# A change to a kernel

A Trainium2 kernel in raw Bass. Each change is traced through the code before it is run; then its result is given, and at the end why.

## The inputs

From the reference program:

~~~python
kernel_name = 'mk_decoder_preln_d1_seqx_r8_5bf762'
~~~

The reference program's inputs, by name, type and shape:

~~~text
x: float32 [32, 128, 128]
ctx_1024: float32 [32, 128, 128]
fside_Bx16xSxS2_0: float32 [32, 16, 128, 128]
fside_SxS2_0: float32 [128, 128]
mask_BxS2_bf0: bool [32, 128]
L0_attn_Wq: float32 [128, 128]
L0_attn_Wk: float32 [128, 128]
L0_attn_Wv: float32 [128, 128]
L0_attn_Wf: float32 [128, 256]
L0_attn_g_norm_w: float32 [32]
L0_attn_Wo: float32 [128, 128]
L0_xattn_Wq: float32 [128, 128]
L0_xattn_bq: float32 [128]
L0_xattn_Wk: float32 [128, 128]
L0_xattn_bk: float32 [128]
L0_xattn_Wv: float32 [128, 128]
L0_xattn_bv: float32 [128]
L0_xattn_Wo: float32 [128, 128]
L0_xattn_bo: float32 [128]
L0_ffn_wi: float32 [512, 128]
L0_ffn_bi: float32 [512]
L0_ffn_wo: float32 [128, 512]
L0_ffn_bo: float32 [128]
L0_ffn_lora_A: float32 [8, 16, 128]
L0_ffn_lora_B: float32 [8, 512, 16]
L0_ffn_gate_w: float32 [8, 128]
L0_ffn_gate_b: float32 [8]
~~~

## The kernel

This version passes the check below. Parts that the changes do not touch are left out, as marked.

~~~python
import concourse.bass as bass
from concourse import mybir
from contextlib import ExitStack
B, T, D = 32, 128, 128
GH, GK, GM = 4, 32, 64
XH, XD = 16, 8
XG = 4
NI = XH // XG
F, E, R = 512, 8, 16
FC = F // 128
PAIRS = B // 2
GROUP = 4
GROUPS = B // GROUP
EPS = 1e-5
EXP_FLOOR = -87.33654
GATE_DIV = 8.0
def need(engine, semaphore, count):
    if isinstance(count, int) and count <= 0:
        return
    engine.wait_ge(semaphore, count)
def hold(engine, semaphore, count, passed):
    if isinstance(count, int) and count <= 0:
# ... lines 23 to 25 left out
def upto(count, most):
    return min(count, most) if isinstance(count, int) else count
def decoder(nc, x, ctx_in, fside, amask, kmask, g_wq, g_wk, g_wv, g_wf, g_norm, g_wo,
# ... lines 29 to 31 left out
    ALU, ACT, AX = mybir.AluOpType, mybir.ActivationFunctionType, mybir.AxisListType
    stack = ExitStack()
    with stack:
        def sb(name, shape, dt=fp32):
            return stack.enter_context(nc.sbuf_tensor(name, shape, dt))
        def sem(name):
            return stack.enter_context(nc.semaphore(name))
        X = sb("X", [128, B, D])
        ident = sb("ident", [128, 128])
        ones = sb("ones", [128, 128])
        minus_half = sb("minus_half", [128, 16])
        eps_tile = sb("eps_tile", [128, 16])
        stats = sb("stats", [128, GROUP, 6])
        meanvar = sb("meanvar", [128, GROUP, 2])
        vareps = sb("vareps", [128, GROUP])
        rstd = sb("rstd", [128, GROUP])
        g_wqkf = sb("g_wqkf", [128, 512])
        g_wv_sb = sb("g_wv_sb", [128, 128])
        g_wo_raw = sb("g_wo_raw", [128, 128])
        g_wo_sb = sb("g_wo_sb", [128, 128])
        g_norm_col = sb("g_norm_col", [128, 1])
# ... lines 53 to 59 stand in the diff
        bk_col = sb("bk_col", [128, 1])
        bv_col = sb("bv_col", [128, 1])
        bv_wide = sb("bv_wide", [128, 128])
        bo_row = sb("bo_row", [1, 128])
        x_bias = sb("x_bias", [128, 128])
        in_head = sb("in_head", [128, XH])
# ... lines 66 to 77 left out
        twos = sb("twos", [1, 128])
        f_bias = sb("f_bias", [128, 128])
        gb_sb = sb("gb_sb", [128, E])
        before = sb("before", [128, E, E])
# ... lines 82 to 94 left out
        def carve(shape):
            n = 1
            for k in shape[1:]:
                n *= k
            part = shared[:, at[0]:at[0] + n]
            at[0] += n
            assert at[0] <= SHARED
            names = "abcde"[:len(shape) - 1]
            if len(names) == 1:
                return part
            return part.rearrange(f"p ({' '.join(names)}) -> p {' '.join(names)}", **dict(zip(names, shape[1:])))
# ... lines 106 to 122 left out
        def bank(i):
            return banks[:, i, :]
        def setup_sync(sp):
            sp.dma_start(X[:, 0:XC, :], x_d[:, 0:XC, :]).then_inc(s_x[0], 16)
            for src, lo in ((g_wq, 0), (g_wk, 128), (g_wf, 256)):
                sp.dma_start(g_wqkf[:, lo:lo + src.shape[1]], src).then_inc(s_gw, 16)
            sp.dma_start(g_wv_sb[:], g_wv).then_inc(s_gw, 16)
            sp.dma_start(g_wo_raw[:], g_wo).then_inc(s_gw, 16)
            for h in range(GH):
                sp.dma_start(g_norm_col[GK * h:GK * h + GK, :], g_norm[:, None]).then_inc(s_gw, 16)
            for i, w in enumerate((x_wq, x_wk, x_wv, x_wo)):
                sp.dma_start(x_w_raw[:, i, :], w).then_inc(s_xw, 16)
            for dst, src in ((bq_raw, x_bq), (bk_col, x_bk), (bv_col, x_bv)):
                sp.dma_start(dst[:], src[:, None]).then_inc(s_xw, 16)
# ... lines 137 to 148 left out
            sp.dma_start(gb_sb[:], gate_b[None, :].broadcast_to([128, E])).then_inc(s_fw, 16)
            for c in range(1, 4):
                sp.dma_start(X[:, c * XC:(c + 1) * XC, :], x_d[:, c * XC:(c + 1) * XC, :]).then_inc(s_x[c], 16)
            sp.dma_start(kmask_sb[:], kmask.rearrange("b s -> (b s)")[None, :].broadcast_to([128, B * 128])).then_inc(s_km, 16)
# ... lines 153 to 158 left out
        def fill(pool, *tiles):
            for tile, value in tiles:
                pool_step(pool, nc.gpsimd.memset(tile[:], value))
        def keep(pool, m, op, base, pattern, per_partition, other=0.0):
            pool_step(pool, nc.gpsimd.affine_select(out=m[:], in_=m[:], compare_op=op, fill=other, base=base,
                                                    pattern=pattern, channel_multiplier=per_partition))
        def in_block(pool, m, heads, width):
            keep(pool, m, ALU.is_ge, 0, [[-width, heads]], 1)
            keep(pool, m, ALU.is_ge, width - 1, [[width, heads]], -1)
        def setup_identity(pool):
            fill(pool, (minus_half, -0.5), (eps_tile, EPS), (ident, 0.0))
            keep(pool, ident, ALU.not_equal, 0, [[-1, 128]], 1, other=1.0)
            pool.sem_inc(s_ident, 1)
        def setup_slot_masks(pool):
            fill(pool, (tri_centred, 1.0 / GATE_DIV), (head_mask, 1.0), (mask_a, -float(GK) ** -0.5), (mask_b, -1.0))
            for m in (tri_centred, mask_a, mask_b):
# ... lines 175 to 184 stand in the diff
        def turn_weights(pieces):
            for place, weight, unit in pieces:
                last = nc.tensor.transpose(place, weight, unit)
            last.then_inc(s_wT, 1)
        def setup_tensor_0(pe):
            pe.wait_ge(s_xw, XW)
            turn_weights((bank(6)[:, 128 * i:128 * i + 128], x_w_raw[:, i, :], ident[:]) for i in range(4))
        def setup_tensor_1(pe):
            pe.wait_ge(s_fw, FW)
            turn_weights((bank(7)[:, 128 * c:128 * c + 128], wi_raw[:, c, :], ident[:]) for c in range(FC))
            pe.wait_ge(s_wcopy, 1)
            turn_weights((bank(6)[:, 128 * c:128 * c + 128], wo_raw[:, c, :], ident[:]) for c in range(FC))
            turn_weights((bank(4)[:, 128 * c:128 * c + 128], lb_raw[:, c, :], ident[:]) for c in range(FC))
            turn_weights(((bank(5)[:, 0:128], la_raw[:], ident[:]), (bank(5)[:, 128:128 + E], gw_raw[:], ident[0:E, 0:E])))
        def setup_tensor_2(pe):
# ... lines 200 to 203 left out
            nc.tensor.matmul(bank(6)[:, 0:128], ones[0:1, :], bo_row[:], start=False, stop=True)
            for c in range(FC):
                nc.tensor.matmul(bank(6)[:, 128:256], bi_wide[:, c, :], woT[:, c, :], start=(c == 0), stop=False)
            nc.tensor.matmul(bank(6)[:, 128:256], twos[:], fbo_row[:], start=False, stop=True).then_inc(s_wT, 1)
        def setup_scalar_0(act):
            act.wait_ge(s_wT, 1)
            nc.scalar.copy(x_wT[:].rearrange("p i d -> p (i d)"), bank(6)).then_inc(s_wcopy, 1)
        def setup_scalar_1(act):
            act.wait_ge(s_wT, 2)
            nc.scalar.copy(wi_s[:, HIGH, :], bank(7)).then_inc(s_wcopy, 1)
            act.wait_ge(s_wT, 3)
            nc.scalar.copy(woT[:].rearrange("p i d -> p (i d)"), bank(6)).then_inc(s_wcopy, 1)
            act.wait_ge(s_wT, 4)
            nc.scalar.copy(lb_s[:, HIGH, :], bank(4)).then_inc(s_wcopy, 1)
            act.wait_ge(s_wT, 5)
            nc.scalar.copy(laT[:], bank(5)[:, 0:128])
            nc.scalar.copy(gwT[:], bank(5)[:, 128:128 + E]).then_inc(s_wcopy, 1)
        def setup_scalar_2(act):
            act.wait_ge(s_wT, 6)
            nc.scalar.copy(x_bias[:], bank(6)[:, 0:128])
            nc.scalar.copy(f_bias[:], bank(6)[:, 128:256]).then_inc(s_wcopy, 1)
        def setup_vector(dve):
            dve.wait_ge(s_const, 1)
            dve.wait_ge(s_gw, GW)
            nc.vector.tensor_scalar(g_wo_sb[:], g_wo_raw[:], g_norm_col[:], float(GK) ** 0.5, ALU.mult,
                                    ALU.mult).then_inc(s_dconst, 1)
            dve.wait_ge(s_xw, XW)
            nc.vector.tensor_reduce(k_mask[:], in_head[:].rearrange("p (i j) -> p j i", j=XG), AX.X, ALU.add)
            nc.vector.tensor_scalar(half_mask[:], amask_sb[:], 0.5, None, ALU.mult)
            nc.vector.tensor_scalar(bq_col[:], bq_raw[:], 0.5 * float(XD) ** -0.5, None, ALU.mult)
            nc.vector.tensor_scalar(bv_wide[:], ones[:], bv_col[:], None, ALU.mult).then_inc(s_dconst, 1)
            dve.wait_ge(s_fw, FW)
            nc.vector.tensor_scalar(neg_bi[:], bi_col[:], -1.0, None, ALU.mult)
            for c in range(FC):
                last = nc.vector.tensor_scalar(bi_wide[:, c, :], ones[:], bi_col[:, c:c + 1], None, ALU.mult)
            last.then_inc(s_dconst, 1)
            dve.wait_ge(s_wcopy, 2)
            nc.vector.tensor_tensor(wi_s[:, LOW, :], bank(7), wi_s[:, HIGH, :], ALU.subtract).then_inc(s_dconst, 1)
            dve.wait_ge(s_wcopy, 4)
            nc.vector.tensor_tensor(lb_s[:, LOW, :], bank(4), lb_s[:, HIGH, :], ALU.subtract).then_inc(s_dconst, 1)
# ... lines 244 to 252 stand in the diff
        Am = carve([128, 2 * GH, 128])
        lg = carve([128, 2 * GH, GM])
# ... lines 255 to 261 stand in the diff
        ss = carve([128, 2 * GH])
        rt = carve([128, 2 * GH])
        rr = carve([128, 2 * GH])
        on = carve([128, 2 * GH, GK])
        onT = carve([128, 2, 128])
        late = at[0]
        wk = carve([128, 2, 512])
        LS = carve([128, 2, 512])
        sg = carve([128, 2, 256])
# ... lines 271 to 277 stand in the diff
        def bc(ap, n):
            return ap[:, None, :].broadcast_to([128, n, ap.shape[1]])
        def inner(ap, n):
            return ap[:, :, None].broadcast_to([128, ap.shape[1], n])
        def gsa_tensor(pe, t, par, gate, turn, intra, mix, finish, ahead):
            def x_turned():
                need(pe, G["xn"], t + 1)
                need(pe, G["sT"], t - 1)
                need(pe, G["onT"], t - 3)
                for b in range(2):
                    last = nc.tensor.transpose(bank(2)[:, 128 * b:128 * b + 128], xn[:, b, :], ident[:])
                last.then_inc(G["xTp"], 1)
            def queries_keys_gates():
                need(pe, G["xT"], t + 1)
                need(pe, G["silu"], t)
                for b in range(2):
                    last = nc.tensor.matmul(bank(b), xT[:, par, b, :], g_wqkf[:], start=True, stop=True)
                last.then_inc(G["z"], 1)
            def decay_sums():
                p = t - 1
                need(pe, G["ls"], p + 1)
                need(pe, G["x1"], t - 4)
                need(pe, G["v"], p)
# ... lines 301 to 307 stand in the diff
            def qk_turned():
                p = t - 1
                need(pe, G["silu"], p + 1)
                need(pe, G["xT"], upto(t + 1, PAIRS))
                need(pe, G["onT"], t - 3)
                for w in range(2):
                    for b in range(2):
                        i = 2 * w + b
                        last = nc.tensor.transpose(bank(2)[:, 128 * i:128 * i + 128], qk[:, b, 128 * w:128 * w + 128], ident[:])
                last.then_inc(G["qkTp"], 1)
            def s_turned():
                p, q = t - 1, 1 - par
                need(pe, G["s"], p + 1)
                need(pe, G["qkT"], p + 1)
                for b in range(2):
                    for c in range(2):
                        i = 2 * b + c
                        last = nc.tensor.transpose(bank(2)[:, 128 * i:128 * i + 128], sp_[:, q, b, 128 * c:128 * c + 128], ident[:])
                last.then_inc(G["sTp"], 1)
# ... lines 327 to 343 stand in the diff
                p = t - 2
                need(pe, G["pp"], p + 1)
                need(pe, G["bm"], p)
                for b in range(2):
                    for c in range(2):
                        i = 2 * b + c
                        last = nc.tensor.transpose(bank(7)[:, 128 * i:128 * i + 128], pp[:, b, 128 * c:128 * c + 128], ident[:])
# ... lines 351 to 363 stand in the diff
                need(pe, G["bm"], p + 1)
# ... lines 365 to 371 stand in the diff
                need(pe, G["on"], t - 3)
                need(pe, G["sT"], upto(t - 1, PAIRS))
                for b in range(2):
                    last = nc.tensor.transpose(bank(2)[:, 128 * b:128 * b + 128],
                                               on[:, GH * b:GH * b + GH, :].rearrange("p h v -> p (h v)"), ident[:])
# ... lines 377 to 383 left out
            if intra:
# ... lines 385 to 389 left out
            if turn:
# ... lines 391 to 393 left out
            if intra:
                slot_logits()
            if turn:
                qk_turned()
            if gate:
                queries_keys_gates()
# ... lines 400 to 411 stand in the diff
                need(act, G["vp"], t - 1)
                nc.scalar.copy(xT[:, par, :, :], bank(2)[:, 0:256].rearrange("p (b t) -> p b t", b=2)).then_inc(G["xT"], 1)
            def absolutes():
                need(act, G["z"], t + 1)
                need(act, G["ls"], t)
                nc.scalar.activation(wk[:], banks[:, 0:2, :], ACT.Abs).then_inc(G["abs"], 1)
            def exps():
                need(act, G["abs"], t + 1)
                nc.scalar.activation(wk[:], wk[:], ACT.Exp, scale=-1.0).then_inc(G["exp1"], 1)
            def logs():
                need(act, G["exp1"], t + 1)
                nc.scalar.activation(wk[:], wk[:], ACT.Ln, bias=1.0).then_inc(G["ln"], 1)
            def sigmoids():
                p = t - 1
                need(act, G["ls"], p + 1)
                need(act, G["silu"], p)
                nc.scalar.activation(sg[:], LS[:, :, 0:256], ACT.Exp).then_inc(G["sig"], 1)
            def decays():
                p = t - 1
                need(act, G["ls"], p + 1)
                need(act, G["s"], p)
                nc.scalar.activation(dec[:], LS[:, :, 256:512], ACT.Exp, scale=1.0 / GATE_DIV).then_inc(G["dec"], 1)
            def decay_exps():
                p, q = t - 1, 1 - par
                need(act, G["csum"], p + 1)
# ... lines 437 to 444 stand in the diff
                need(act, G["o"], p - 1)
                nc.scalar.copy(vS[:, q, :, :], bank(3)[:, 0:256].rearrange("p (b v) -> p b v", b=2)).then_inc(G["v"], 1)
            def qk_turned():
# ... lines 448 to 450 left out
                nc.scalar.copy(qkT[:, q, :, :, :].rearrange("p w b t -> p (w b t)"), bank(2)).then_inc(G["qkT"], 1)
            def s_turned():
                p, q = t - 1, 1 - par
                need(act, G["sTp"], p + 1)
                need(act, G["b"], p - 1)
                nc.scalar.copy(spT[:, q, :, :, :].rearrange("p b c t -> p (b c t)"), bank(2)).then_inc(G["sT"], 1)
            def slot_exps():
                need(act, G["shift"], t - 1)
                nc.scalar.activation(lg[:], lg[:], ACT.Exp).then_inc(G["p"], 1)
            def weights_turned():
# ... lines 461 to 470 stand in the diff
                need(act, G["on"], p - 1)
                nc.scalar.copy(un[:, q, :], bank(6)[:, 0:256]).then_inc(G["un"], 1)
            def outputs_turned():
                p = t - 4
# ... lines 475 to 480 stand in the diff
                outputs_turned()
            if gate:
                x_turned()
            if turn:
# ... lines 485 to 487 left out
            if gate:
                absolutes()
            if intra:
# ... lines 491 to 498 stand in the diff
                logs()
            if intra:
# ... lines 501 to 522 stand in the diff
                need(dve, G["ln"], p + 1)
                need(dve, G["csum"], p)
                need(dve, G["dec"], p)
                nc.vector.scalar_tensor_tensor(LS[:].rearrange("p b n -> p (b n)"),
                                               banks[:, 0:2, :].rearrange("p b n -> p (b n)"), 0.0,
                                               wk[:].rearrange("p b n -> p (b n)"), ALU.min, ALU.subtract).then_inc(G["ls"], 1)
            def silu():
                p = t - 1
                need(dve, G["sig"], p + 1)
                need(dve, G["qkTp"], p)
                nc.vector.tensor_tensor(qk[:], banks[:, 0:2, 0:256], sg[:], ALU.mult).then_inc(G["silu"], 1)
            def slots():
                p, q = t - 1, 1 - par
                need(dve, G["eminus"], p + 1)
# ... lines 537 to 543 stand in the diff
                need(dve, G["a"], p + 1)
                need(dve, G["l"], p)
                nc.vector.tensor_tensor(Am[:], banks[:, 4:6, :].rearrange("p a (h t) -> p (a h) t", t=128),
                                        bc(mask_a[:], 2 * GH), ALU.mult).then_inc(G["am"], 1)
# ... lines 548 to 562 stand in the diff
                nc.vector.tensor_reduce(rs[:, q, :], lg[:], AX.X, ALU.add).then_inc(G["sum"], 1)
            def causal_mix():
                p = t - 3
                need(dve, G["b"], p + 1)
                need(dve, G["o"], p)
                nc.vector.tensor_tensor(Bm[:], banks[:, 6:8, :].rearrange("p a (h t) -> p (a h) t", t=128),
                                        bc(mask_b[:], 2 * GH), ALU.mult).then_inc(G["bm"], 1)
            def mean_squares():
# ... lines 571 to 573 left out
                nc.vector.scalar_tensor_tensor(rt[:], rs[:, q, :], GK * EPS, rs[:, q, :], ALU.mult, ALU.mult).then_inc(G["rt"], 1)
                need(dve, G["sq"], p + 1)
                nc.vector.tensor_reduce(ss[:], sq[:].rearrange("p (h v) -> p h v", v=GK), AX.X, ALU.add).then_inc(G["ss"], 1)
# ... lines 577 to 579 left out
            def outputs_normalised():
# ... lines 581 to 583 left out
                nc.vector.tensor_tensor(on[:], un[:, q, :].rearrange("p (h v) -> p h v", v=GK), inner(rr[:], GK),
                                        ALU.mult).then_inc(G["on"], 1)
            def add_to_stream():
                p = t - 4
                need(dve, G["y"], p + 1)
                x1 = X[:, bass.ds(2 * p, 2), :]
# ... lines 590 to 597 stand in the diff
                causal_attention()
            if turn:
                silu()
            if mix:
                causal_mix()
            if ahead:
                statistics()
            if intra:
                slot_logits()
                slot_maxima()
            if turn:
# ... lines 609 to 616 stand in the diff
                add_to_stream()
            if gate:
                log_sigmoid()
        def gsa_rstd(pool, p):
            need(pool, G["aggr"], 2 * (p + 1))
            need(pool, G["rstd"], p)
            nc.gpsimd.tensor_tensor(vareps[:, 0:2], meanvar[:, 0:2, 1], eps_tile[:, 0:2], ALU.add).then_inc(G["vareps"], 1)
# ... lines 624 to 637 stand in the diff
                need(pool, G["ss"], p)
                nc.gpsimd.tensor_tensor(sq[:], un[:, q, :], un[:, q, :], ALU.mult).then_inc(G["sq"], 1)
            def root():
                p = t - 3
                need(pool, G["rt2"], p + 1)
                need(pool, G["on"], p)
                nc.gpsimd.tensor_tensor(rr[:], rt[:], minus_half[:, 0:2 * GH], ALU.pow).then_inc(G["r"], 1)
            def slot_weights():
# ... lines 646 to 648 left out
                nc.gpsimd.tensor_tensor(pp[:].rearrange("p b m -> p (b m)"), lg[:].rearrange("p h m -> p (h m)"),
                                        Ep[:, q, :, :].rearrange("p b m -> p (b m)"), ALU.mult).then_inc(G["pp"], 1)
            def roots_ahead():
                gsa_rstd(pool, t + 1)
            if ahead:
                roots_ahead()
            if turn:
                heads_apart()
            if intra:
# ... lines 658 to 675 left out
        VPAD = XG * (32 + XD)
        vp = sb("c_vpad", [128, 2, NI * VPAD])
# ... lines 678 to 687 left out
        C = {n: sem("c_" + n) for n in (
            "stats", "aggr", "vareps", "rstd", "xn", "xbias", "Tp", "T", "qkp", "q", "k", "kbd", "cm", "fm",
# ... lines 690 to 693 left out
        def x_tensor(pe, m, q, norm, project, scores, attend, finish):
            n = 2 * m + q
            o = 1 - q
            def score(i):
# ... lines 698 to 700 left out
                rows = slice(32 * i, 32 * i + 32)
                nc.tensor.matmul(bank(SCORE_BANKS[i]), qx[rows, o, :], kbd[rows, o, :, :].rearrange("p j s -> p (j s)"),
                                 start=True, stop=True).then_inc(C["sc"], 1)
            def inputs_turned():
                need(pe, C["xn"], n + 3)
# ... lines 706 to 708 left out
                nc.tensor.transpose(bank(0)[:, 0:128], xn2[:], ident[:])
                nc.tensor.transpose(bank(0)[:, 128:256], ctxb[:, q, :], ident[:]).then_inc(C["Tp"], 1)
# ... lines 711 to 725 left out
            def reciprocals_turned():
# ... lines 727 to 730 left out
                nc.tensor.transpose(bank(0)[:, 0:128], rx[:].rearrange("p h d -> p (h d)"), ident[:]).then_inc(C["Rp"], 1)
            def weights_turned(i):
                need(pe, C["ex"], 4 * n + i + 1)
                if i == 1:
                    need(pe, C["ptA"], n)
                else:
                    need(pe, C["ptD"], 3 * n + max(0, i - 1))
                for j in range(XG):
                    last = nc.tensor.transpose(bank(2 + i % 2)[:, 128 * j:128 * j + 128], P[:, q, XG * i + j, :], ident[:])
                last.then_inc(C["pt"], 1)
            def mix(i, par):
                for j in range(XG):
                    last = nc.tensor.matmul(bank(7)[32 * i:32 * i + 32, 0:128],
                                            vp[:, par, VPAD * i + 32 * j:VPAD * i + 32 * j + 32],
# ... lines 745 to 755 left out
            if attend:
                weights_turned(0)
# ... lines 758 to 765 left out
            if attend:
                weights_turned(1)
# ... lines 768 to 775 left out
            if attend:
                weights_turned(2)
            if scores:
                score(3)
            if attend:
                mix_values(1)
                reciprocals_turned()
                weights_turned(3)
                mix_values(2)
        def x_scalar(act, m, q, norm, project, scores, attend, finish):
            n = 2 * m + q
            o = 1 - q
            def exps(batch, par, i):
                need(act, C["tt"], 4 * batch + i + 1)
                for h in range(XG * i, XG * i + XG):
                    last = nc.scalar.activation(P[:, par, h, :], P[:, par, h, :], ACT.Exp, bias=mn[:, par, h:h + 1], scale=-1.0,
                                                accum_out=rsx[:, par, h:h + 1])
                last.then_inc(C["ex"], 1)
            def inputs_turned():
# ... lines 795 to 797 left out
                nc.scalar.copy(cT[:, q, :], bank(0)[:, 128:256]).then_inc(C["T"], 1)
            def queries_keys():
                need(act, C["qkp"], n + 3)
                need(act, C["sc"], 4 * n + 4)
                nc.scalar.activation(qx[:, q, :], bank(0)[:, 0:128], ACT.Identity, bias=bq_col[:],
                                     scale=0.5 * float(XD) ** -0.5).then_inc(C["q"], 1)
                need(act, C["kbd"], n + 2)
                nc.scalar.activation(kx[:], bank(0)[:, 128:256], ACT.Identity, bias=bk_col[:]).then_inc(C["k"], 1)
            def reciprocals_turned():
                need(act, C["Rp"], n + 1)
                need(act, C["oT"], n)
                nc.scalar.copy(RT[:], bank(0)[:, 0:128]).then_inc(C["RT"], 1)
            def weights_turned():
                need(act, C["pt"], 4 * n + 4)
                need(act, C["pv"], 4 * n)
                nc.scalar.copy(PTs[:, 3, :], bank(3)).then_inc(C["ptA"], 1)
# ... lines 814 to 830 left out
        def x_vector(dve, m, q, norm, project, scores, attend, finish):
# ... lines 832 to 843 left out
            def statistics():
                need(dve, C["xn"], n + 3)
                need(dve, C["aggr"], n + 3)
                nc.vector.bn_stats(stats[:, 0, :], x_row(m, q, 3)).then_inc(C["stats"], 1)
            def aggregates():
                need(dve, C["vareps"], n + 3)
                hold(dve, C["stats"], n + 4, s_passed)
                nc.vector.bn_aggr(meanvar[:, 0, :], stats[:, 0, :]).then_inc(C["aggr"], 1)
            def normalise():
                need(dve, C["rstd"], n + 4)
                need(dve, C["Tp"], n + 3)
                nc.vector.tensor_scalar(xn2[:], x_row(m, q, 3), meanvar[:, 0, 0:1], rstd[:, 0:1],
                                        ALU.subtract, ALU.mult).then_inc(C["xn"], 1)
            def masks():
                need(dve, C["fm"], n + 2)
                km = kmask_sb[:, bass.ds((n + 2) * T, T)]
                nc.vector.scalar_tensor_tensor(cm[:], km, -3.0e38, half_mask[:], ALU.mult, ALU.add).then_inc(C["cm"], 1)
            def outputs():
# ... lines 862 to 864 left out
                nc.vector.tensor_tensor(oTs[:], bank(7)[:, 0:128], RT[:], ALU.mult).then_inc(C["oT"], 1)
            def weights_turned(i):
                need(dve, C["pt"], 4 * n + i + 1)
                need(dve, C["pv"], 4 * n - 3 + i)
                nc.vector.tensor_copy(PTs[:, i, :], bank(2 + i % 2)).then_inc(C["ptD"], 1)
# ... lines 870 to 872 left out
            def reciprocals_spread():
                need(dve, C["rc"], n + 1)
                need(dve, C["Rp"], n)
                nc.vector.tensor_copy(rx[:], inner(rc[:], XD)).then_inc(C["rx"], 1)
# ... lines 877 to 880 left out
            def values():
                need(dve, C["yv"], n + 2)
                need(dve, C["pv"], 4 * n)
                dst = vp[:, o, :].rearrange("p (i j w) -> p i j w", i=NI, j=XG)[:, :, :, 0:XD]
                nc.vector.tensor_copy(dst, bank(0)[:, 128:256].rearrange("p (i j d) -> p i j d", i=NI, j=XG)).then_inc(C["v"], 1)
# ... lines 886 to 914 left out
        def x_pool(pool, m, q, norm, project, scores, attend, finish):
# ... lines 916 to 919 left out
            def roots():
                need(pool, C["aggr"], n + 4)
                need(pool, C["rstd"], n + 3)
                nc.gpsimd.tensor_tensor(vareps[:, 0:1], meanvar[:, 0, 1:2], eps_tile[:, 0:1], ALU.add).then_inc(C["vareps"], 1)
                need(pool, C["vareps"], n + 4)
                need(pool, C["xn"], n + 3)
                nc.gpsimd.tensor_tensor(rstd[:, 0:1], vareps[:, 0:1], minus_half[:, 0:1], ALU.pow).then_inc(C["rstd"], 1)
            def biases():
# ... lines 928 to 930 left out
                nc.gpsimd.tensor_tensor(fm[:, q, :, :], fs[:, q, :, :], bc(cm[:], XH), ALU.add).then_inc(C["fm"], 1)
            def keys_apart():
                need(pool, C["k"], n + 3)
                need(pool, C["sc"], 4 * n + 4)
                nc.gpsimd.tensor_tensor(kbd[:, q, :, :], bc(kx[:], XG), inner(k_mask[:], 128), ALU.mult).then_inc(C["kbd"], 1)
# ... lines 936 to 948 left out
        def x_loads(sp):
            def load(m, q):
                n = 2 * m + q
                need(sp, C["Tp"], n - 1)
                sp.dma_start(ctxb[:, q, :], ctx_in[bass.ds(n, 1)].rearrange("o s d -> (o s) d")).then_inc(s_ctx[q], 16)
                need(sp, C["fm"], n - 1)
                bias = fside[bass.ds(n, 1)].rearrange("o h t s -> (o t) h s")
                for half in range(2):
                    rows = slice(64 * half, 64 * half + 64)
                    sp.dma_start(fs[rows, q, :, :], bias[rows, :, :]).then_inc(s_fs[q], 16)
# ... lines 959 to 991 left out
        def f_tensor(pe, m, q, norm, route, expert):
# ... lines 993 to 999 left out
            def logits():
# ... lines 1001 to 1005 left out
                last.then_inc(M["lg"], 1)
# ... lines 1007 to 1061 left out
        def f_scalar(act, m, q, norm, route, expert):
            t = 2 * m + q
            p = t - 1
            def relu(c):
                need(act, M["i1"], FC * p + c + 1)
                need(act, M["h"], FC * (p - 1) + c + 1)
                nc.scalar.activation(r1[:, c, :], bank(2 + c % 2), ACT.Relu, bias=bi_col[:, c:c + 1]).then_inc(M["r1"], 1)
            def x_turned():
                need(act, M["Tp"], t + 1)
                need(act, M["x_low"], t - 1)
                nc.scalar.copy(xT3[:, q, :], bank(1)).then_inc(M["xT"], 1)
            def x_high():
                need(act, M["xT"], t + 1)
                need(act, M["i1"], FC * (t - 1))
                nc.scalar.copy(xs[:, q, HIGH, :], xT3[:, q, :]).then_inc(M["x_high"], 1)
            def lora_inner():
                need(act, M["up"], t + 1)
                need(act, M["u_low"], t)
                nc.scalar.copy(uT[:], bank(1)).then_inc(M["uT"], 1)
                need(act, M["uT"], t + 1)
                need(act, M["um"], t)
                nc.scalar.copy(us[:, HIGH, :], uT[:]).then_inc(M["u_high"], 1)
            def gate_exps():
                need(act, M["sh"], t + 1)
                need(act, M["den"], t)
                nc.scalar.activation(ex[:], lgt[:], ACT.Exp).then_inc(M["ex"], 1)
# ... lines 1088 to 1101 left out
        def f_vector(dve, m, q, norm, route, expert):
# ... lines 1103 to 1110 left out
            def statistics():
                need(dve, M["aggr"], GROUP * (t + 1))
                src = x3(1)
                for b in range(GROUP):
                    nc.vector.bn_stats(stats[:, b, :], src[:, b, :]).then_inc(M["stats"], 1)
                need(dve, M["vareps"], t + 1)
                hold(dve, M["stats"], GROUP * (t + 2), s_passed)
                for b in range(GROUP):
                    nc.vector.bn_aggr(meanvar[:, b, :], stats[:, b, :]).then_inc(M["aggr"], 1)
            def normalise():
                need(dve, M["rstd"], t + 2)
                need(dve, M["Tp"], t + 1)
                src = x3(1)
                for b in range(GROUP):
                    last = nc.vector.tensor_scalar(xn3[:, b, :], src[:, b, :], meanvar[:, b, 0:1], rstd[:, b:b + 1],
                                                   ALU.subtract, ALU.mult)
                last.then_inc(M["xn"], 1)
# ... lines 1128 to 1131 left out
                step(nc.vector.tensor_reduce(rmx[:], lgt[:], AX.X, ALU.max), "mx")
# ... lines 1133 to 1146 left out
            def choices():
                need(dve, M["rank"], t + 1)
                need(dve, M["hp"], t)
                wide = inner(rank[:], R)
# ... lines 1151 to 1153 left out
                nc.vector.scalar_tensor_tensor(h1, wide, 1.0, h0, ALU.is_equal, ALU.subtract).then_inc(M["hot"], 1)
            def gates():
                step(nc.vector.tensor_scalar(top[:], rank[:], 2.0, None, ALU.is_lt), "top")
                step(nc.vector.tensor_tensor(top[:], top[:], ex[:].rearrange("p b e -> p (b e)"), ALU.mult), "et")
                nc.vector.tensor_reduce(num[:], top[:].rearrange("p (b e) -> p b e", e=E), AX.X, ALU.add).then_inc(M["num"], 1)
                step(nc.vector.tensor_reduce(den[:], ex[:], AX.X, ALU.add), "den")
# ... lines 1160 to 1162 left out
                need(dve, M["bias"], t - 1)
                nc.vector.tensor_tensor(vs[:, q, :], num[:], rden[:], ALU.mult).then_inc(M["vs"], 1)
            def chosen_inner():
# ... lines 1166 to 1168 left out
                for w in range(2):
                    for part in (HIGH, LOW):
                        last = nc.vector.tensor_tensor(um[:, q, w, part, :], bank(5 + w), us[:, part, :], ALU.mult)
# ... lines 1172 to 1177 left out
            def add_to_stream():
# ... lines 1179 to 1182 left out
                for b in range(GROUP):
                    last = nc.vector.scalar_tensor_tensor(y3[:, o, b, :], bank(7)[:, 128 * b:128 * b + 128], vs[:, o, b:b + 1],
                                                          old[:, b, :], ALU.mult, ALU.add)
# ... lines 1186 to 1202 left out
            if norm:
                normalise()
# ... lines 1205 to 1208 left out
        def f_pool(pool, m, q, norm, route, expert):
            t = 2 * m + q
            def roots():
                need(pool, M["aggr"], GROUP * (t + 2))
                need(pool, M["rstd"], t + 1)
                nc.gpsimd.tensor_tensor(vareps[:], meanvar[:, :, 1], eps_tile[:, 0:GROUP], ALU.add).then_inc(M["vareps"], 1)
                need(pool, M["vareps"], t + 2)
                need(pool, M["xn"], t + 1)
                nc.gpsimd.tensor_tensor(rstd[:], vareps[:], minus_half[:, 0:GROUP], ALU.pow).then_inc(M["rstd"], 1)
            def x_low():
                need(pool, M["x_high"], t + 1)
                nc.gpsimd.tensor_tensor(xs[:, q, LOW, :], xT3[:, q, :], xs[:, q, HIGH, :], ALU.subtract).then_inc(M["x_low"], 1)
            def u_low():
                need(pool, M["u_high"], t + 1)
                nc.gpsimd.tensor_tensor(us[:, LOW, :], uT[:], us[:, HIGH, :], ALU.subtract).then_inc(M["u_low"], 1)
            def output_bias():
                need(pool, M["vs"], t + 1)
                need(pool, M["added"], t)
                nc.gpsimd.tensor_tensor(gated_bias[:], bc(f_bias[:], GROUP), inner(vs[:, q, :], 128), ALU.mult).then_inc(M["bias"], 1)
                need(pool, M["bias"], t + 1)
                x3 = X[:, bass.ds(GROUP * t, GROUP), :]
# ... lines 1230 to 1243 left out
        def f_stores(sp):
            for q in range(2):
                sp.sem_inc(s_out[q], 16)
            with sp.Fori(0, GROUPS // 2, 1) as m:
                for q in range(2):
                    g = 2 * m + q
                    sp.wait_ge(M["out"], g + 1)
                    sp.dma_start(out_d[:, bass.ds(GROUP * g, GROUP), :], y3[:, q, :, :]).then_inc(s_out[q], 16)
# ... lines 1252 to 1260 left out
        def _(pool):
# ... lines 1262 to 1274 left out
            pool.wait_ge(G["xn"], PAIRS)
# ... lines 1276 to 1289 left out
            pool.wait_ge(C["xn"], B)
# ... lines 1291 to 1299 left out
        @blk.scalar
        def _(act):
            gsa = lambda *a: gsa_scalar(act, *a)
# ... lines 1303 to 1308 stand in the diff
            setup_scalar_1(act)
            act.wait_ge(s_const, 1)
            gsa_peeled(gsa, 2)
# ... lines 1312 to 1342 left out
        def _(dve):
            gsa = lambda *a: gsa_vector(dve, *a)
            cross = lambda *a: x_vector(dve, *a)
# ... lines 1346 to 1352 stand in the diff
            setup_vector(dve)
            gsa_peeled(gsa, 2)
            dve.wait_ge(s_x[1], 16)
            gsa_peeled(gsa, 3)
# ... lines 1357 to 1363 left out
            dve.wait_ge(G["xn"], PAIRS)
# ... lines 1365 to 1378 left out
            dve.wait_ge(C["xn"], B)
# ... lines 1380 to 1391 left out
        def _(pe):
# ... lines 1393 to 1417 left out
            pe.wait_ge(G["lgts"], PAIRS)
# ... lines 1419 to 1457 left out
~~~

## The check

Each version is built for the chip and then run in the instruction-level simulator with its race detector on. The run must end, and the outputs must be finite and agree with the reference within bounds. A version can fail by a data race, a semaphore race, a deadlock, NaN or inf, wrong values, a read of memory that it has not written, or a refusal by the build. The simulator fills memory that was never written with NaN and refuses most reads of bytes that still belong to an earlier tile. The race detector takes semaphore waits and drains, with what follows from them, as order. Queue order serves between TensorE's matmuls and transposes, except in the row-tile case below; on another engine it does not order a compute instruction's write after an earlier compute instruction's read, whatever the distance. It also counts as data races, when nothing orders them, two engines on one PSUM bank and 32-partition quadrant, reads included; two matmuls from different row tiles of one tiling mode into one bank and quadrant; and two Pool instructions in which different Q7 cores both read or both write the same 16 partitions, the cores being counted from each operand's start partition. A wait on an engine's compute instruction covers its earlier compute instructions. Most reads of SBUF or PSUM bytes last written under another tensor's name are refused, padding included.

## Change 1, to the kernel above

~~~diff
--- before.py
+++ after.py
@@ -53,7 +53,8 @@
         mask_a = sb("mask_a", [128, 128])
         mask_b = sb("mask_b", [128, 128])
         tri_centred = sb("tri_centred", [128, 128])
-        head_mask = sb("head_mask", [128, GH])
+        head_mask = sb("head_mask", [128, 2])
+        neg_mean = sb("neg_mean", [128, GROUP])
         x_wT = sb("x_wT", [128, 4, 128])
         bq_raw = sb("bq_raw", [128, 1])
         bq_col = sb("bq_col", [128, 1])
@@ -175,10 +176,13 @@
                 keep(pool, m, ALU.is_ge, 0, [[1, 128]], -1)
             pool_step(pool, nc.gpsimd.tensor_scalar(tri_centred[0:T // 2, :], tri_centred[0:T // 2, :], -1.0 / GATE_DIV, None,
                                                     ALU.add))
-            in_block(pool, head_mask, GH, GK)
+            for g in range(2):
+                rows = head_mask[64 * g:64 * g + 64, :]
+                keep(pool, rows, ALU.is_ge, 0, [[-GK, 2]], 1)
+                keep(pool, rows, ALU.is_ge, GK - 1, [[GK, 2]], -1)
             pool.sem_inc(s_masks, 1)
         def setup_constants(pool):
-            fill(pool, (ppbd, 0.0), (ones, 1.0), (twos, 2.0), (vp, 0.0), (in_head, 1.0), (before, 1.0))
+            fill(pool, (ones, 1.0), (twos, 2.0), (vp, 0.0), (in_head, 1.0), (before, 1.0))
             keep(pool, before, ALU.is_gt, 0, [[1, E], [-1, E]], 0)
             in_block(pool, in_head, XH, XD)
             pool.sem_inc(s_const, 1)
@@ -244,9 +248,8 @@
         xn = carve([128, 2, 128])
         xT = carve([128, 2, 2, 128])
         qkT = carve([128, 2, 2, 2, 128])
-        qbd = carve([128, 2, 2, GH, 128])
+        qbd = carve([128, 2, 2, 2, 128])
         Ep = carve([128, 2, 2, 256])
-        Em = carve([128, 2, 256])
         sp_ = carve([128, 2, 2, 256])
         spT = carve([128, 2, 2, 2, 128])
         vS = carve([128, 2, 2, 128])
@@ -255,7 +258,7 @@
         mx = carve([128, 2 * GH])
         rs = carve([128, 2, 2 * GH])
         pp = carve([128, 2, 256])
-        ppbd = carve([128, 2, 2, 2, 2, 128])
+        ppT = carve([128, 2, 2, 2, 128])
         Bm = carve([128, 2 * GH, 128])
         un = carve([128, 2, 256])
         sq = carve([128, 256])
@@ -271,7 +274,7 @@
         dec = carve([128, 2, 256])
         qk = carve([128, 2, 256])
         G = {n: sem("g_" + n) for n in (
-            "stats", "aggr", "vareps", "rstd", "xn", "xTp", "xT", "z", "abs", "exp1", "ln", "ls", "sig", "dec",
+            "stats", "aggr", "vareps", "rstd", "neg", "xn", "xTp", "xT", "z", "abs", "exp1", "ln", "ls", "sig", "dec",
             "silu", "qkTp", "qkT", "qbd", "csum", "eminus", "s", "sTp", "sT", "a", "am", "l", "vp", "v",
             "lgts", "mx", "shift", "p", "sum", "pp", "ppTp", "ppT", "b", "bm", "o", "un", "sq", "ss", "rt", "rt2", "r",
             "on", "onTp", "onT", "y", "x1")}
@@ -301,7 +304,7 @@
                 nc.tensor.matmul(bank(3), tri_centred[:], LS[:, :, 256:512], start=True, stop=True).then_inc(G["csum"], 1)
             def values():
                 p, q = t - 1, 1 - par
-                need(pe, G["eminus"], p + 1)
+                need(pe, G["s"], p + 1)
                 for b in range(2):
                     last = nc.tensor.matmul(bank(3)[:, 128 * b:128 * b + 128], xT[:, q, b, :], g_wv_sb[:], start=True, stop=True)
                 last.then_inc(G["vp"], 1)
@@ -327,17 +330,19 @@
             def attention():
                 p, q = t - 2, par
                 need(pe, G["qbd"], p + 1)
-                need(pe, G["lgts"], p)
+                need(pe, G["shift"], p)
                 for b in range(2):
-                    last = nc.tensor.matmul(bank(4 + b), qkT[:, q, 1, b, :], qbd[:, q, b, :, :].rearrange("p h t -> p (h t)"),
-                                            start=True, stop=True)
+                    for g in range(2):
+                        rows = slice(64 * g, 64 * g + 64)
+                        last = nc.tensor.matmul(bank(4 + g)[:, 256 * b:256 * b + 256], qkT[rows, q, 1, b, :],
+                                                qbd[rows, q, b, :, :].rearrange("p h t -> p (h t)"), start=True, stop=True)
                 last.then_inc(G["a"], 1)
             def slot_logits():
                 p, q = t - 2, par
                 need(pe, G["am"], p + 1)
                 for b in range(2):
                     for h in range(GH):
-                        last = nc.tensor.matmul(bank(4)[:, 256 * b + GM * h:256 * b + GM * h + GM], Am[:, GH * b + h, :],
+                        last = nc.tensor.matmul(bank(4)[:, 256 * b + GM * h:256 * b + GM * h + GM], Am[:, 4 * (h // 2) + 2 * b + h % 2, :],
                                                 sp_[:, q, b, GM * h:GM * h + GM], start=True, stop=True)
                 last.then_inc(G["l"], 1)
             def weights_turned():
@@ -351,13 +356,15 @@
                 last.then_inc(G["ppTp"], 1)
             def slot_mix():
                 p, q = t - 3, 1 - par
-                need(pe, G["ppT"], 2 * (p + 1))
+                need(pe, G["ppT"], p + 1)
                 need(pe, G["sT"], p + 1)
                 need(pe, G["un"], p)
                 for b in range(2):
                     for c in range(2):
-                        last = nc.tensor.matmul(bank(6 + b)[:, 256 * c:256 * c + 256], spT[:, q, b, c, :],
-                                                ppbd[:, q, b, c, :, :].rearrange("p h t -> p (h t)"), start=True, stop=True)
+                        for half in range(2):
+                            rows, i = slice(64 * half, 64 * half + 64), 2 * b + c
+                            last = nc.tensor.matmul(bank(6 + half)[:, 128 * i:128 * i + 128], spT[rows, q, b, c, :],
+                                                    ppT[rows, q, b, c, :], start=True, stop=True)
                 last.then_inc(G["b"], 1)
             def outputs():
                 p, q = t - 3, 1 - par
@@ -365,7 +372,7 @@
                 need(pe, G["v"], p + 1)
                 for b in range(2):
                     for h in range(GH):
-                        last = nc.tensor.matmul(bank(6)[:, 128 * b + GK * h:128 * b + GK * h + GK], Bm[:, GH * b + h, :],
+                        last = nc.tensor.matmul(bank(6)[:, 128 * b + GK * h:128 * b + GK * h + GK], Bm[:, 4 * (h % 2) + 2 * b + h // 2, :],
                                                 vS[:, q, b, GK * h:GK * h + GK], start=True, stop=True)
                 last.then_inc(G["o"], 1)
             def outputs_turned():
@@ -400,12 +407,20 @@
             if mix:
                 outputs()
             if turn:
+                s_turned()
                 values()
-                s_turned()
             if finish:
                 project_out()
             if intra:
                 weights_turned()
+        def gsa_normalise(act, p):
+            need(act, G["neg"], p + 1)
+            need(act, G["xTp"], p)
+            for b in range(2):
+                last = nc.scalar.activation(xn[:, b, :], X[:, 2 * p + b, :] if isinstance(p, int) else
+                                            X[:, bass.ds(2 * p + b, 1), :].rearrange("p a d -> p (a d)"),
+                                            ACT.Identity, bias=neg_mean[:, b:b + 1], scale=rstd[:, b:b + 1])
+            last.then_inc(G["xn"], 1)
         def gsa_scalar(act, t, par, gate, turn, intra, mix, finish, ahead):
             def x_turned():
                 need(act, G["xTp"], t + 1)
@@ -437,8 +452,8 @@
                 need(act, G["s"], p)
                 need(act, G["pp"], p - 1)
                 csum = bank(3).rearrange("p (b m) -> p b m", b=2)
-                nc.scalar.activation(Em[:], csum, ACT.Exp, scale=-1.0)
-                nc.scalar.activation(Ep[:, q, :, :], csum, ACT.Exp).then_inc(G["eminus"], 1)
+                nc.scalar.activation(Ep[:, q, :, :], csum, ACT.Exp)
+                nc.scalar.activation(csum, csum, ACT.Exp, scale=-1.0).then_inc(G["eminus"], 1)
             def values():
                 p, q = t - 1, 1 - par
                 need(act, G["vp"], p + 1)
@@ -461,10 +476,7 @@
                 p, q = t - 2, par
                 need(act, G["ppTp"], p + 1)
                 need(act, G["b"], p - 1)
-                src = bank(7).rearrange("p (b c t) -> p b c t", b=2, c=2)
-                for half in range(2):
-                    rows = slice(64 * half, 64 * half + 64)
-                    nc.scalar.copy(ppbd[rows, q, :, :, half, :], src[rows, :, :, :]).then_inc(G["ppT"], 1)
+                nc.scalar.copy(ppT[:, q, :, :, :].rearrange("p b c t -> p (b c t)"), bank(7)).then_inc(G["ppT"], 1)
             def outputs():
                 p, q = t - 3, 1 - par
                 need(act, G["o"], p + 1)
@@ -475,6 +487,8 @@
                 need(act, G["onTp"], p + 1)
                 need(act, G["y"], p)
                 nc.scalar.copy(onT[:].rearrange("p b t -> p (b t)"), bank(2)[:, 0:256]).then_inc(G["onT"], 1)
+            def normalise():
+                gsa_normalise(act, t + 1)
             if turn:
                 sigmoids()
             if finish:
@@ -491,8 +505,6 @@
                 slot_exps()
             if gate:
                 exps()
-            if turn:
-                values()
             if mix:
                 outputs()
             if gate:
@@ -501,22 +513,18 @@
                 weights_turned()
             if turn:
                 s_turned()
+            if ahead:
+                normalise()
+            if turn:
+                values()
         def gsa_stats(dve, p):
-            need(dve, G["xn"], p)
             need(dve, G["aggr"], 2 * p)
             for b in range(2):
                 nc.vector.bn_stats(stats[:, b, :], X[:, 2 * p + b, :]).then_inc(G["stats"], 1)
-            need(dve, G["vareps"], p)
+            need(dve, G["neg"], p)
             hold(dve, G["stats"], 2 * p + 2, s_passed)
             for b in range(2):
                 nc.vector.bn_aggr(meanvar[:, b, :], stats[:, b, :]).then_inc(G["aggr"], 1)
-        def gsa_normalise(dve, p):
-            need(dve, G["rstd"], p + 1)
-            need(dve, G["xTp"], p)
-            for b in range(2):
-                last = nc.vector.tensor_scalar(xn[:, b, :], X[:, 2 * p + b, :], meanvar[:, b, 0:1], rstd[:, b:b + 1],
-                                               ALU.subtract, ALU.mult)
-            last.then_inc(G["xn"], 1)
         def gsa_vector(dve, t, par, gate, turn, intra, mix, finish, ahead):
             def log_sigmoid():
                 p = t
@@ -537,7 +545,7 @@
                 need(dve, G["dec"], p + 1)
                 need(dve, G["l"], p - 1)
                 nc.vector.scalar_tensor_tensor(sp_[:, q, :, :].rearrange("p b m -> p (b m)"),
-                                               dec[:].rearrange("p b m -> p (b m)"), 1.0, Em[:].rearrange("p b m -> p (b m)"),
+                                               dec[:].rearrange("p b m -> p (b m)"), 1.0, bank(3),
                                                ALU.subtract, ALU.mult).then_inc(G["s"], 1)
             def causal_attention():
                 p = t - 2
@@ -548,15 +556,16 @@
             def slot_logits():
                 p, q = t - 2, par
                 need(dve, G["l"], p + 1)
-                need(dve, G["pp"], p)
-                nc.vector.tensor_tensor(lg[:], bank(4).rearrange("p (h m) -> p h m", m=GM),
-                                        Ep[:, q, :, :].rearrange("p b (h m) -> p (b h) m", m=GM), ALU.mult).then_inc(G["lgts"], 1)
+                lgp = bank(4).rearrange("p (h m) -> p h m", m=GM)
+                nc.vector.tensor_tensor(lgp, lgp, Ep[:, q, :, :].rearrange("p b (h m) -> p (b h) m", m=GM), ALU.mult).then_inc(G["lgts"], 1)
             def slot_maxima():
                 p = t - 2
+                lgp = bank(4).rearrange("p (h m) -> p h m", m=GM)
                 need(dve, G["lgts"], p + 1)
-                nc.vector.tensor_reduce(mx[:], lg[:], AX.X, ALU.max).then_inc(G["mx"], 1)
+                nc.vector.tensor_reduce(mx[:], lgp, AX.X, ALU.max).then_inc(G["mx"], 1)
                 need(dve, G["mx"], p + 1)
-                nc.vector.tensor_tensor(lg[:], lg[:], inner(mx[:], GM), ALU.subtract).then_inc(G["shift"], 1)
+                need(dve, G["pp"], p)
+                nc.vector.tensor_tensor(lg[:], lgp, inner(mx[:], GM), ALU.subtract).then_inc(G["shift"], 1)
             def slot_sums():
                 p, q = t - 2, par
                 need(dve, G["p"], p + 1)
@@ -590,8 +599,6 @@
                 nc.vector.tensor_tensor(x1, bank(3)[:, 0:256].rearrange("p (b d) -> p b d", b=2), x1, ALU.add).then_inc(G["x1"], 1)
             def statistics():
                 gsa_stats(dve, t + 1)
-            def normalise():
-                gsa_normalise(dve, t + 1)
             if finish:
                 outputs_normalised()
             if intra:
@@ -609,8 +616,6 @@
                 slots()
             if intra:
                 slot_sums()
-            if ahead:
-                normalise()
             if mix:
                 mean_squares()
             if finish:
@@ -624,14 +629,19 @@
             need(pool, G["vareps"], p + 1)
             need(pool, G["xn"], p)
             nc.gpsimd.tensor_tensor(rstd[:, 0:2], vareps[:, 0:2], minus_half[:, 0:2], ALU.pow).then_inc(G["rstd"], 1)
+            need(pool, G["rstd"], p + 1)
+            for b in range(2):
+                last = nc.gpsimd.tensor_scalar(neg_mean[:, b:b + 1], meanvar[:, b, 0:1], rstd[:, b:b + 1], -1.0, ALU.mult,
+                                               ALU.mult)
+            last.then_inc(G["neg"], 1)
         def gsa_pool(pool, t, par, gate, turn, intra, mix, finish, ahead):
             def heads_apart():
                 p, q = t - 1, 1 - par
                 need(pool, G["qkT"], p + 1)
                 need(pool, G["a"], p - 1)
-                for b in range(2):
-                    last = nc.gpsimd.tensor_tensor(qbd[:, q, b, :, :], bc(qkT[:, q, 0, b, :], GH), inner(head_mask[:], 128), ALU.mult)
-                last.then_inc(G["qbd"], 1)
+                queries = qkT[:, q, 0, :, :][:, :, None, :].broadcast_to([128, 2, 2, 128])
+                heads = head_mask[:, None, :, None].broadcast_to([128, 2, 2, 128])
+                nc.gpsimd.tensor_tensor(qbd[:, q, :, :, :], queries, heads, ALU.mult).then_inc(G["qbd"], 1)
             def squares():
                 p, q = t - 3, 1 - par
                 need(pool, G["un"], p + 1)
@@ -1303,6 +1313,7 @@
             cross = lambda *a: x_scalar(act, *a)
             experts = lambda *a: f_scalar(act, *a)
             nc.scalar.preload_act_table_set("natural_log_exp_and_others")
+            gsa_normalise(act, 0)
             gsa_peeled(gsa, 0)
             setup_scalar_0(act)
             gsa_peeled(gsa, 1)
@@ -1346,7 +1357,6 @@
             experts = lambda *a: f_vector(dve, *a)
             dve.wait_ge(s_x[0], 16)
             gsa_stats(dve, 0)
-            gsa_normalise(dve, 0)
             gsa_peeled(gsa, 0)
             dve.wait_ge(s_masks, 1)
             gsa_peeled(gsa, 1)
~~~

### Trace

1. The diff, hunk by hunk:
   - `head_mask` shrinks to [128, 2]; `neg_mean` [128, 4] is new. The mask is built in two 64-row groups, and the `ppbd` fill goes.
   - `qbd` halves, `Em` goes, `ppbd` becomes `ppT`, and semaphore "neg" is added.
   - PE `values` waits on "s" and moves after `s_turned`.
   - `attention` uses 64-row matmuls into banks 4 and 5 and waits on "shift". `slot_logits` and `outputs` re-index `Am` and `Bm`. `slot_mix` uses 64-row matmuls into banks 6 and 7.
   - Normalisation moves from VectorE to ScalarE, using `neg_mean`.
   - `decay_exps` writes its negative exponential back into bank 3. VectorE `slots` reads bank 3.
   - ScalarE `weights_turned` becomes one copy, and ScalarE `values` moves to the end.
   - VectorE logits stay in bank 4 until the shift. Pool adds the `neg` product and makes `qbd` in one instruction.

2. Mask. For g = 1, rows 64..127 count from r = 0. The two selects keep r - 32h >= 0 and 31 + 32h - r >= 0. Column 0 therefore holds rows 64..95 and column 1 rows 96..127, which are heads 2 and 3. For g = 0 they are heads 0 and 1. `qbd` multiplies `qkT` by this mask with shape [128, b, head, t], and both inputs start at partition 0. The shapes agree.

3. Could the row tiles in `attention` collide? Rows 0..63 go to bank 4 and rows 64..127 to bank 5, at columns 256b..256b+255. The Trainium skill's PSUM page reports a collision for different row tiles in one bank and quadrant; these have separate banks. `Am` becomes [g, b, h%2], index 4g + 2b + h%2. For b = 1, h = 3 that is 4 + 2 + 1 = 7, which the consumer's `4 * (h // 2) + 2 * b + h % 2` also gives.

4. `slot_mix`: half 0 goes to bank 6 and half 1 to bank 7, slice i = 2b + c. Head 2c + half lies at 4·half + 2b + c. For b = 0, h = 2 (c = 1, half = 0) the index is 1, and `4 * (h % 2) + 2 * b + h // 2` gives 1. `ppT` rows 64·half hold that head's 64 slots, since `weights_turned` transposes `pp[:, b, 128c...]` to slice i. Bank 7 at trip t = 3: `need(pe, G["ppT"], 1)` means the single ScalarE copy of pair 0 has read it. One increment per pair matches `p + 1`. The next bank 7 transpose waits "bm", so the mix has been read.

5. Is bank 4 free before `attention` rewrites it? For pair p the wait is "shift" >= p, which is pair p-1's last VectorE read through `lgp`. Bank 5 was read earlier still by "am". On VectorE, the in-place `lgts` write follows the "am" read through "am", PE "l", and `need(dve, G["l"], p + 1)`. The reduce waits `lgts`. The shift waits `mx`, and its write of `lg` waits "pp" at p. Each instruction has just one PSUM tensor input. This place closes.

6. ScalarE normalisation. Pair 0: VectorE waits `s_x[0]`, runs `bn_stats` and `bn_aggr`, Pool makes vareps, rstd and neg, and ScalarE waits "neg" >= 1. X, rstd and neg_mean are therefore written before `xn`. The formula rstd·x - mean·rstd is right. Reuse: Pool waits "xn" >= p before it overwrites rstd, and neg_mean follows that wait. VectorE waits "neg" >= p before rewriting `meanvar`. `xn` is rewritten after "xTp" >= p. The two Pool `neg_mean` writes touch different columns, each core on its own partitions. The last one's increment covers the first.

7. Could the new order lock? At t = 1, PE `values` needs "s" = 1, which needs "eminus" = 1 and "dec" = 1 from ScalarE. ScalarE issues those before its late `values` wait on "vp". PE `s_turned` needs "s" and "qkT" only. ScalarE `normalise` waits "neg" 3, fed by VectorE statistics and Pool `roots_ahead` at the head of its trip. No cycle shows in the printed waits. Some helper call lines are left out.

8. Bank 3 across engines. PE writes `csum` and increments "csum"; ScalarE waits it. VectorE `slots` waits "eminus" >= p + 1 before reading bank 3. PE `values` waits "s" >= p + 1 before overwriting columns 0..255, so VectorE's read is finished. Across engines it is ordered.

9. Within ScalarE, bank 3 is now handled by two adjacent lines: `nc.scalar.activation(Ep[:, q, :, :], csum, ACT.Exp)` and `nc.scalar.activation(csum, csum, ACT.Exp, scale=-1.0).then_inc(G["eminus"], 1)`. The first reads all 512 fp32 columns of bank 3. The second writes the same 2 KiB on 128 partitions. Does anything order that write after the first one's read? The first instruction carries no `then_inc`, and no `need`, wait or drain stands between the two. Before the change both lines only read `csum` and wrote separate SBUF tiles, so no order was needed.

10. Do the earlier waits supply it? `need(act, G["csum"], p + 1)`, "s" and "pp" all come before the first activation. "eminus" fires on the second, too late. The check states that on an engine other than TensorE, queue order does not order a write after an earlier read, whatever the distance. The Trainium skill's PSUM page calls the ScalarE queue strict FIFO, which is issue order and supplies no semaphore or drain here. The in-place read of the second instruction is its own operand and is not the trouble; the first one's read is. At p = 0 (t = 1), p = 1 and p = 15 the pair of lines is the same, so the gap is met on the first turn trip.

11. Remaining space and setup: `ppbd` and `Em` vanish and `qbd` halves, while `neg_mean` adds 16 bytes. `ppT` is wholly written by its copy before use, so the removed fill is not missed.

12. Forecast: indexing, row tiles, normalisation and cross-engine waits hold on the printed lines. The fault met first, present on every schedule, is the unordered ScalarE read of bank 3 for `Ep` against the in-place exponential write to the same bank. The expected report is a data race.

Verdict before the run: it fails with a data race (chance of passing: 7 in 100).

### Result

The version deadlocked.

~~~text
DeadlockException: Deadlock detected!
simulate(): machine quiescent with 14 timeline(s) still parked — deadlock:
  Core 0: ACT waits for PE, PE waits for ACT.
  The program has branches, so an instruction said to be still to come may never run.
  Core 0: ACT is stuck at I-904 (EventSemaphore, just before kernel.py:479): g_ppTp (Sem151) is 2 and must be >= 3. PE I-3821 (Matmult, kernel.py:355) would add 1, but comes 6 instructions after I-3814, where PE is stuck; 7 more instructions would add to it.
  Core 0: PE is stuck at I-3814 (Matmult, kernel.py:389): g_v (Sem144) is 3 and must be >= 4. ACT I-915 (TensorCopy, kernel.py:461) would add 1, but comes 8 instructions after I-904, where ACT is stuck; 6 more instructions would add to it.
  Core 0: DVE is stuck at I-1922 (TensorTensor, kernel.py:599): g_y (Sem165) is 0 and must be >= 1. PE I-3815 (Matmult, kernel.py:389) would add 1, but comes 1 instruction after I-3814, where PE is stuck; 9 more instructions would add to it.
  Core 0: PL is stuck at I-311 (EventSemaphore, just before kernel.py:628): g_aggr (Sem117) is 12 and must be >= 14. DVE I-1945 (BNStatsAggregate, kernel.py:527) would add 1, but comes 14 instructions after I-1922, where DVE is stuck; 7 more instructions would add to it.
  Core 0: SP is stuck at I-5691 (FusedRegOps, just before kernel.py:963): c_Tp (Sem173) is 0 and must be >= 1. PE I-4360 (Ma
~~~

## Trying a fix

The lock is at t = 4, the first trip with project_out. ScalarE weights_turned (p = 2) waits g_ppTp >= 3. PE gives that increment in weights_turned, after project_out. PE is stuck at line 389, likely project_out, which needs g_v >= 4: bank 3 of pair 3 read. That increment is in ScalarE values, which the change moved behind weights_turned. VectorE's g_y wait follows from it; the message's SP line is cut. PE must turn the weights before project_out; they need only "pp" and "bm". This keeps the late ScalarE values, which moving it back would not. Separately, step 9's unordered bank 3 read and in-place write remain. A counted read and a wait can part them; "eminus" counted twice per pair needs no new semaphore.

~~~diff
--- before.py
+++ after.py
@@ -410,8 +410,8 @@
                 s_turned()
                 values()
+            if intra:
+                weights_turned()
             if finish:
                 project_out()
-            if intra:
-                weights_turned()
         def gsa_normalise(act, p):
             need(act, G["neg"], p + 1)
@@ -453,5 +453,6 @@
                 need(act, G["pp"], p - 1)
                 csum = bank(3).rearrange("p (b m) -> p b m", b=2)
-                nc.scalar.activation(Ep[:, q, :, :], csum, ACT.Exp)
+                nc.scalar.activation(Ep[:, q, :, :], csum, ACT.Exp).then_inc(G["eminus"], 1)
+                need(act, G["eminus"], 2 * p + 1)
                 nc.scalar.activation(csum, csum, ACT.Exp, scale=-1.0).then_inc(G["eminus"], 1)
             def values():
@@ -542,5 +543,5 @@
             def slots():
                 p, q = t - 1, 1 - par
-                need(dve, G["eminus"], p + 1)
+                need(dve, G["eminus"], 2 * (p + 1))
                 need(dve, G["dec"], p + 1)
                 need(dve, G["l"], p - 1)
~~~

PE weights_turned no longer waits behind g_v, so ScalarE reaches values and releases project_out and g_y. The transposes keep their waits on bank 7. The in-place exponential now follows the counted read of bank 3, and VectorE waits for both increments. The risks are a left-out wait on "eminus" still counting one per pair, or another fault past trip 4 that the deadlock hid. Both seem less likely than a pass. Chance of passing: 79 in 100.

The patched version passed the check.

The run confirms that the patched version ends with no reported race; it was not run on a chip. The PE swap cures the lock and gives up only `project_out()` going ahead of a wait on "pp". "PE must turn the weights before project_out" is too strong: ScalarE's `values()` placed before its `weights_turned()` would also break the cycle. The "eminus" hunk was not tested alone, so its need is not proven; it assumes that no left-out line waits on "eminus".

## Why change 1 failed

Each engine waits in program order, as the code and message show, so a wait also holds back every increment queued behind it. Before the change ScalarE called `values()` ahead of `weights_turned()`, so "v" rose before ScalarE waited for the transposes. The dependences themselves are acyclic, so an order of calls can cure the lock. A chip would hang too; the Trainium skill's page on debugging hangs lists unsatisfiable semaphore waits as a cause.

The trace in hindsight. Step 7 went wrong: "No cycle shows in the printed waits." It tried PE at t = 1 only, where `finish` is off, and never set ScalarE's late `values()` against PE's `project_out()`. The wait inside `project_out()` is unprinted, but its need is visible: `add_to_stream` reads the projection from `bank(3)[:, 0:256]`, the columns that PE's `values()` fills and ScalarE's copies under "v". Step 8 followed bank 3 only up to PE `values()` and left out this next writer.

Step 12 repeated the error of step 7 when it said that the cross-engine waits hold, and its forecast of a data race as the report was wrong. Of the two `csum` activations of steps 9 and 10 the first message names no race, and the patched version parts the pair with a wait. By the check's stated rule a wait or an explicit drain is called for.

To carry over. When a bank's evacuating copy moves later in one engine's trip, list the bank's next writer on the other engine and check that nothing queued behind that writer is awaited before the copy. Do this for each set of stages that runs together; here the lock first shows where all of them are on, at t = 4.
